# A change to a kernel

A Trainium2 kernel in raw Bass. Each change is traced through the code before it is run; then its result is given, and at the end why.

## The inputs

The reference program's inputs, by name, type and shape:

~~~text
L0_attn_x: float32 [16, 512, 128]
L0_attn_qkv_w: float32 [128, 128]
L0_attn_temp: float32 [16, 1]
L0_attn_out_w: float32 [128, 128]
L0_attn_out_b: float32 [128]
L0_ffn_W1: float32 [4, 128, 512]
L0_ffn_b1: float32 [4, 512]
L0_ffn_W2: float32 [4, 512, 128]
L0_ffn_b2: float32 [4, 128]
L0_ffn_Wg: float32 [128, 4]
L0_ffn_bg: float32 [4]
L1_attn_w_qkv: float32 [128, 384]
L1_attn_w_proj: float32 [128, 128]
L1_attn_b_proj: float32 [128]
L1_ffn_expert_sel: float32 [32, 128]
L1_ffn_keys: float32 [32, 128, 64]
L1_ffn_values: float32 [32, 64, 128]
~~~

## The kernel

This version passes the check below. Parts that the changes do not touch are left out, as marked.

~~~python
from contextlib import ExitStack
import numpy as np
import concourse.bass as bass
from concourse import mybir
ALU = mybir.AluOpType
ACT = mybir.ActivationFunctionType
AXX = mybir.AxisListType.X
F32 = mybir.dt.float32
F32R = mybir.dt.float32r
BF16 = mybir.dt.bfloat16
FP16 = mybir.dt.float16
P = 128
D = 128
BATCH, SEQ = 16, 512
BLK = SEQ // P
TILES = BATCH
PAIRS = TILES // 2
HEADS, HD = 16, 8
E0, FF0 = 4, 512
FB0 = FF0 // P
E1, FF1 = 32, 64
FB1 = E1 * FF1 // P
PER1 = P // FF1
TOP1 = 4
LEAD = 4
RING1 = 8
BIG = 3.0e38
LN_EPS = 1e-5
GROUPS, HPG = 4, 4
# ... lines 30 to 36 stand in the diff
KIND = (0, 1, 0, 3, 4, 3)
HP = 2
def token_constants():
    c = {}
    c["ident"] = np.eye(P, dtype=np.float32)
    s = np.zeros((P, E0, P), np.float32)
    for e in range(E0):
        s[e, e, :] = 1
    c["sel_expert"] = s.reshape(P, -1)
    s = np.zeros((P, FB1, P), np.float32)
    for part in range(3):
        for e in range(E1):
            s[part * E1 + e, e // PER1, (e % PER1) * FF1:(e % PER1 + 1) * FF1] = 1
# ... lines 50 to 54 left out
    for j in range(HPG):
        small[32 * j + 3 * HD, 10] = 1
    for ch in range(P):
        small[ch, 16 + ch // HD] = 1
# ... lines 59 to 61 left out
    for ch in range(P):
        s[ch // HD, ch] = 1
    c["head_rows"] = s
    s = np.zeros((P, GROUPS, 4, P), np.float32)
    for g in range(GROUPS):
        for j in range(HPG):
            for d in range(HD):
                ch, r = (HPG * g + j) * HD + d, 32 * j + d
                s[ch, g, 0, r] = s[ch, g, 0, r + HD] = 1
                s[ch, g, 1, r + 2 * HD] = 1
                s[ch, g, 2, r] = s[ch, g, 2, r + 2 * HD] = 1
                s[ch, g, 3, r + HD] = 1
    c["stack"] = s.reshape(P, -1)
    theta = (np.float32(1.0) / np.float32(10000.0) ** (np.arange(0, HD, 2, dtype=np.float32) / np.float32(HD))
             * np.float32(3.0)).astype(np.float32)
    ang = (np.arange(SEQ, dtype=np.float32)[:, None] * theta[None, :]).astype(np.float32)
    cos, sin = np.cos(ang.astype(np.float64)), np.sin(ang.astype(np.float64))
    col = np.arange(SEQ)
    pos = BLK * (col % P) + col // P
    ch = np.arange(P) % HD
# ... lines 82 to 85 left out
def macaron(nc, x_in, w, const, out):
    whole = ExitStack()
    with whole:
        def sem(name):
            return whole.enter_context(nc.semaphore(name))
        def persistent(name, shape, dt=F32):
            return whole.enter_context(nc.sbuf_tensor(name, shape, dt))
        ps = whole.enter_context(nc.psum_tensor("ps", [P, 8, 512], F32))
# ... lines 94 to 103 left out
        xnT = persistent("xnT", [P, SEQ])
        xnT_hl = [persistent(f"xnT_hl{b}", [P, 2, SEQ], F32R) for b in range(2)]
# ... lines 106 to 110 left out
        def early_sb(name, shape, dt=F32):
            return early.enter_context(nc.sbuf_tensor(name, shape, dt))
# ... lines 113 to 126 left out
        onehotT = [early_sb(f"onehotT{b}", [P, SEQ], BF16) for b in range(2)]
# ... lines 128 to 130 left out
        temp_b = early_sb("temp_b", [P, HEADS])
        temp_ind = early_sb("temp_ind", [P, HEADS])
# ... lines 133 to 138 left out
        def ffn0_sb(name, shape, dt=F32):
            return ffn0_own.enter_context(nc.sbuf_tensor(name, shape, dt))
        x_masked = [ffn0_sb(f"x_masked{b}", [P, E0, 2, SEQ], F32R) for b in range(2)]
        g32 = ffn0_sb("g32", [P, FB0, SEQ])
        g_hi = ffn0_sb("g_hi", [P, FB0, SEQ], F32R)
        g_lo = ffn0_sb("g_lo", [P, FB0, SEQ], F32R)
        ffn0_own.close()
        att0_own = ExitStack()
        def att0_sb(name, shape, dt=F32):
            return att0_own.enter_context(nc.sbuf_tensor(name, shape, dt))
        w32 = [att0_sb(f"w32_{b}", [P, SEQ]) for b in range(4)]
        wsq = [att0_sb(f"wsq{b}", [P, SEQ]) for b in range(4)]
        norm2 = att0_sb("norm2", [P, 1])
        inv2 = att0_sb("inv2", [P, 1])
        norm_ind = att0_sb("norm_ind", [P, HEADS])
        smax = att0_sb("smax", [P, BLK])
        sexp = att0_sb("sexp", [P, BLK, HEADS])
        ssum = att0_sb("ssum", [P, BLK])
        pi = [att0_sb(f"pi{b}", [P, BLK, P]) for b in range(2)]
        piT = att0_sb("piT", [P, SEQ])
        pi_rows = att0_sb("pi_rows", [P, SEQ])
        pi_sum = att0_sb("pi_sum", [P, 1])
        prod = att0_sb("prod", [P, SEQ])
        dots = att0_sb("dots", [P, 4])
        outT = att0_sb("outT", [P, SEQ])
        att0_own.close()
        early.close()
        def ffn1_memory():
            with ExitStack() as own:
                def sb(name, shape, dt=F32):
                    return own.enter_context(nc.sbuf_tensor(name, shape, dt))
                m = dict(
# ... lines 171 to 174 left out
                    gateT=[sb(f"gateT{b}", [P, SEQ], BF16) for b in range(2)],
                    relu=sb("relu", [P, 4, SEQ]), m32=sb("m32", [P, RING1, SEQ]),
                    hi=sb("hi", [P, RING1, SEQ], F32R), lo=sb("lo", [P, RING1, SEQ], F32R),
                    yT=sb("yT", [P, SEQ]))
            return m
        ffn1_mem = ffn1_memory()
        late = ExitStack()
        def late_sb(name, shape, dt=F32):
            return late.enter_context(nc.sbuf_tensor(name, shape, dt))
        w_qk = late_sb("w_qk", [P, 4, 2, P], F32R)
        w_v = late_sb("w_v", [P, P])
        w_o = late_sb("w_o", [P, P])
        out_b1 = late_sb("out_b1", [P, D])
        stack_sel = late_sb("stack_sel", [P, GROUPS, 4, P], F32R)
        cos_t = late_sb("cos_t", [P, SEQ])
        sin_t = late_sb("sin_t", [P, SEQ])
# ... lines 191 to 200 stand in the diff
        prob = late_sb("prob", [P, HP, BLK, SEQ])
        prob_lo = late_sb("prob_lo", [P, HP, BLK, SEQ], FP16)
        v32 = late_sb("v32", [P, BLK, D])
        vrest = late_sb("vrest", [P, 2, BLK, D])
        v_parts = [late_sb(f"v_parts{b}", [P, BLK, HEADS, VC], BF16) for b in range(2)]
        o_sum = late_sb("o_sum", [P, HPG * BLK, HD])
        o_rcp = late_sb("o_rcp", [P, HPG * BLK])
        o_all = late_sb("o_all", [P, BLK, D])
        oT = late_sb("oT", [P, SEQ])
        late.close()
        x_first, x_rest, w_in, stage_free = sem("x_first"), sem("x_rest"), sem("w_in"), sem("stage_free")
        consts, setup = sem("consts"), sem("setup")
# ... lines 213 to 216 left out
        def sig(ph, name):
            ph = KIND[ph]
            if (ph, name) not in signals:
                signals[ph, name] = sem(f"{name}_{ph}")
            return signals[ph, name]
# ... lines 222 to 270 left out
        PASS1, PASS2, OB, MISC = 0, 2, 6, 7
        def prob_hi(s):
            return prob[:, s].bitcast(BF16).rearrange("p b (n two) -> p b n two", two=2)[:, :, :, 1]
        def wide(bank, rows=P, dt=F32):
            v = ps[0:rows, bank, :]
            return v if dt == F32 else v.bitcast(dt)
        def rows4(bank):
            return ps[:, bank, :].rearrange("p (b n) -> p b n", b=BLK)
# ... lines 279 to 326 left out
        def _(pool):
# ... lines 328 to 360 left out
            for ph in range(3):
                if ph == 1:
                    for b in range(2):
                        last = pool.memset(pi[b][:], 0.0)
                    last.then_inc(sig(1, "zeroed"), 1)
# ... lines 366 to 373 left out
            for ph in (3, 4, 5):
                if ph in FFN1_PH:
# ... lines 376 to 378 left out
                    last.then_inc(sig(ph, "zeroed"), 1)
                    over_tiles(pool, ph, *low_parts(ph, m))
                else:
                    def bias(t):
# ... lines 383 to 400 left out
                    def value_rest(t, p, i):
                        pool.wait_ge(sig(4, "v_part"), t * 2 + i + 1)
                        parts = v_parts[p][:, :, :, HD * i:HD * i + HD]
                        cur = v32 if i == 0 else vrest[:, 0]
                        pool.tensor_tensor(vrest[:, i].rearrange("p b (h d) -> p b h d", d=HD),
                                           cur[:].rearrange("p b (h d) -> p b h d", d=HD), parts,
                                           ALU.subtract).then_inc(sig(4, "v_rest"), 1)
                    def step4(t, p, h, more):
# ... lines 409 to 411 left out
                        if h == 3 and more:
                            bias(n)
                        if h in (6, 8) and more:
                            rope_sum(n, h // 8)
                        pool.wait_ge(sig(4, "prob"), t * 2 * HEADS + 2 * h + 2)
                        s, kb = h % HP, slice(BLK - POOL_KB, BLK)
                        pool.tensor_tensor(prob_lo[:, s, kb], prob[:, s, kb], prob_hi(s)[:, kb],
                                           ALU.subtract).then_inc(sig(4, "lo_pool"), 1)
                        if h == 4 and more:
                            x_low(n, q)
                        if h in (7, 8) and more:
                            rope_low(n, q, h - 7)
                        if h in (9, 12) and more:
# ... lines 425 to 431 stand in the diff
                        bias(t)
                        x_low(t, p)
# ... lines 434 to 440 stand in the diff
                            step4(t, p, h, True)
                    def body4(t, p, more):
                        for h in range(EARLY, HEADS):
                            step4(t, p, h, more)
                        if more:
                            for h in range(EARLY):
                                step4(t + 1, 1 - p, h, two_more(t))
                    over_tiles(pool, 4, head4, body4)
                barrier(pool, ph + 1)
        @block.scalar
        def _(act):
            def copy(o, i):
                return act.activation(o, i, ACT.Copy)
            def transposed(ph, t, p):
                act.wait_ge(sig(ph, "tr"), t + 1)
                copy(xnT[:], wide(TR)).then_inc(sig(ph, "xnT"), 1)
                copy(xnT_hl[p][:, 0, :], wide(TR)).then_inc(sig(ph, "x_hi"), 1)
            def ffn0(ph):
                def hot(t, p):
                    act.wait_ge(sig(ph, "hotT"), t + 1)
                    src = wide(SM, dt=BF16)[0:3 * E0, 512:1024]
# ... lines 462 to 467 left out
                def body(t, p, more):
                    for fb in range(FB0):
                        act.wait_ge(sig(ph, "h"), t * FB0 + fb + 1)
                        act.activation(g32[:, fb, :], wide(H0 + fb % 2), ACT.Gelu).then_inc(sig(ph, "gelu"), 1)
# ... lines 472 to 478 left out
            def ffn1(ph):
# ... lines 480 to 483 left out
                def gateT(t, p):
                    act.wait_ge(sig(ph, "gT"), t + 1)
                    copy(m["gateT"][p][0:3 * E1, :], wide(TR, dt=BF16)[0:3 * E1, 0:512])\
# ... lines 487 to 490 left out
                def y_out(t):
                    act.wait_ge(sig(ph, "y"), t + 1)
                    copy(m["yT"][:], wide(Y1)).then_inc(sig(ph, "yT"), 1)
                def step(t, p, fb, more, before=None):
                    act.wait_ge(sig(ph, "h"), t * FB1 + fb + 1)
                    act.activation(m["relu"][:, fb % 4, :], wide(h1_bank[fb]), ACT.Relu)\
# ... lines 497 to 499 left out
                    elif before is not None:
                        high(before, FB1 - 1)
# ... lines 502 to 507 left out
                def head(t, p):
                    transposed(ph, t, p)
                    sigmoid(t, p)
                    act.wait_ge(sig(ph, "zeroed"), 1 + FIRST[ph] // TILES)
# ... lines 512 to 514 left out
                def body(t, p, more):
                    for fb in range(LEAD, FB1):
                        step(t, p, fb, more)
                    if more:
                        for fb in range(LEAD):
                            if fb == LEAD - 1:
                                y_out(t)
                            step(t + 1, 1 - p, fb, True, before=t)
# ... lines 523 to 526 left out
            def attention0():
                ph = 1
                def step(t, k, here):
                    if here(0):
                        act.wait_ge(sig(ph, "piT"), t + 1)
                        copy(piT[:], wide(PT)).then_inc(sig(ph, "piT_sb"), 1)
# ... lines 533 to 537 left out
                    if here(0):
                        act.wait_ge(sig(ph, "pi_rows"), t + 1)
                        act.activation(pi_rows[:], wide(PR), ACT.Copy, accum_out=pi_sum[:])\
                           .then_inc(sig(ph, "pi_sum"), 1)
                    if here(2):
                        act.wait_ge(sig(ph, "w"), t + 3)
                        a = (k + 2) % 4
                        act.activation(wsq[a][:], wide(WT), ACT.Square, accum_out=norm2[:])\
                           .then_inc(sig(ph, "wsq"), 1)
                        copy(w32[a][:], wide(WT)).then_inc(sig(ph, "w32"), 1)
                three_deep(act, step)
            def attention1():
                ph = 4
                one_row = small[:, 10:11]
# ... lines 552 to 564 stand in the diff
                    copy(xnT_hl[p][:, 0, :], wide(MISC)).then_inc(sig(ph, "x_hi"), 1)
                def head_b(t, p):
                    act.wait_ge(sig(ph, "v"), t + 1)
                    copy(v32[:], rows4(MISC)).then_inc(sig(ph, "v32"), 1)
                    part(t, p, 0)
                def part(t, p, i):
                    if i > 0:
                        act.wait_ge(sig(ph, "v_rest"), 2 * t + i)
                    else:
                        act.wait_ge(sig(ph, "v32"), t + 1)
                    src = v32 if i == 0 else vrest[:, i - 1]
                    copy(v_parts[p][:, :, :, HD * i:HD * i + HD], src[:].rearrange("p b (h d) -> p b h d", d=HD))\
                        .then_inc(sig(ph, "v_part" if i < 2 else "v_parts"), 1)
                def rope_high(t, p, a):
                    act.wait_ge(sig(ph, "rope_sum"), t * 2 + a + 1)
                    copy(qk_hl[p][:, a, 0], rope[:, 2]).then_inc(sig(ph, "qk_hi"), 1)
                def exps(t, h):
                    s = h % HP
                    for half in range(2):
                        act.wait_ge(sig(ph, "st"), t * 2 * HEADS + 2 * h + half + 1)
                        b0 = PASS2 + 2 * half
                        act.activation(prob[:, s, 2 * half:2 * half + 2, :], ps[:, b0:b0 + 2, :], ACT.Exp,
                                       scale=SCALE).then_inc(sig(ph, "prob"), 1)
                def project(t):
                    act.wait_ge(sig(ph, "oT"), t + 1)
                    copy(oT[:], wide(MISC)).then_inc(sig(ph, "oT_sb"), 1)
                def step(t, p, h, more, before=None):
# ... lines 592 to 598 stand in the diff
                            project(before)
                    if h == 3:
                        queries(t, 1, q_sh[:, 1, :], "qsh")
# ... lines 602 to 608 stand in the diff
                        queries(t, 2, q_sh[:, 0, :], "qsh")
                    if h in (7, 8) and more:
                        rope_high(n, q, h - 7)
# ... lines 612 to 618 stand in the diff
                        queries(t, 3, q_sh[:, 1, :], "qsh")
# ... lines 620 to 626 stand in the diff
                        part(n, q, 2)
                    if h == 15 and more:
                        queries(n, 0, q_sh[:, 0, :], "qsh")
                def head(t, p):
                    head_a(t, p)
                    head_b(t, p)
                    for a in range(2):
# ... lines 634 to 643 stand in the diff
                        step(t, p, h, True)
                def body(t, p, more):
                    for h in range(EARLY, HEADS):
                        step(t, p, h, more)
                    if more:
                        for h in range(EARLY):
                            step(t + 1, 1 - p, h, two_more(t), before=t)
                    else:
                        project(t)
                over_tiles(act, ph, head, body)
            ffn0(0)
            barrier(act, 1)
# ... lines 656 to 666 left out
        def _(dve):
# ... lines 668 to 689 left out
            def normalise(ph, t, part):
# ... lines 691 to 700 left out
                else:
                    dve.wait_ge(sig(ph, "rstd"), t + 1)
                    for b in range(BLK):
                        last = dve.tensor_scalar(xn[:, b, :], x_block(ph, t, b),
                                                 meanvar[:, b, 0:1], rstd[:, b:b + 1],
                                                 ALU.subtract, ALU.mult)
# ... lines 707 to 710 left out
            def bias_parts():
# ... lines 712 to 720 left out
                for k in range(2):
                    once.step(dve.tensor_scalar(bias_r[:, 0, k], bias_p[:, 0, k], small[:, 3 * k:3 * k + 1],
                                                None, ALU.mult))
                    once.settle()
                    once.step(dve.scalar_tensor_tensor(out=bias_r[:, 1, k], in0=bias_p[:, 1, k],
                                                       scalar=small[:, 3 * k + 1:3 * k + 2],
                                                       in1=bias_r[:, 0, k], op0=ALU.mult, op1=ALU.add))
                    once.settle()
                    once.step(dve.scalar_tensor_tensor(out=bias_m[:, k], in0=bias_p[:, 2, k],
                                                       scalar=small[:, 3 * k + 2:3 * k + 3],
                                                       in1=bias_r[:, 1, k], op0=ALU.mult, op1=ALU.add))
# ... lines 732 to 734 left out
            def attention0_weights():
                dve.wait_ge(consts, 16 * 6)
                once.step(dve.tensor_tensor(temp_ind[:], temp_b[:], small[:, 16:16 + HEADS], ALU.mult))
# ... lines 738 to 741 left out
            def ffn0(ph):
                rc = Chain(dve, sig(ph, "route_steps"), 8)
                ac = Chain(dve, sig(ph, "add_steps"), BLK * E0)
                def route(t, p):
                    rc.tile(t)
                    dve.wait_ge(sig(ph, "lg"), t + 1)
                    lg = ps[:, SM, 0:BLK * E0].rearrange("p (b e) -> p b e", e=E0)
# ... lines 749 to 751 left out
                    rc.step(dve.tensor_reduce(best[:], logit[:], AXX, ALU.max))
# ... lines 753 to 756 left out
                    rc.step(dve.tensor_tensor(equal[:], equal[:], small[:, 6:10].unsqueeze(1).broadcast_to(bc),
                                              ALU.mult))
                    rc.settle()
                    rc.step(dve.tensor_reduce(first[:], equal[:], AXX, ALU.max))
# ... lines 761 to 764 left out
                    rc.step(dve.tensor_scalar(half_hot[p][:], logit[:], 0.5, None, ALU.mult))
# ... lines 766 to 770 left out
                def masked(t, p, e):
                    dve.wait_ge(sig(ph, "mask"), t * E0 + e + 1)
                    dve.tensor_tensor(x_masked[p][:, e], xnT_hl[p][:].bitcast(F32),
                                      wide(MASK + e % 2).unsqueeze(1).broadcast_to([P, 2, SEQ]),
                                      ALU.mult).then_inc(sig(ph, "x_masked"), 1)
# ... lines 776 to 778 left out
                def add_y(t, p, tb):
                    dve.wait_ge(sig(ph, "y"), t * BLK + tb + 1)
                    xt = x_block(ph, t, tb)
                    for e in range(E0):
                        last = dve.scalar_tensor_tensor(
                            out=xt, in0=ps[:, Y0 + tb % 2, e * D:e * D + D].unsqueeze(1),
                            scalar=half_hot[p][:, tb, e:e + 1],
                            in1=xt, op0=ALU.mult, op1=ALU.add)
# ... lines 787 to 835 left out
            def ffn1(ph):
                m = ffn1_mem
                rc = Chain(dve, sig(ph, "route_steps"), 11)
                def top(t, stage):
# ... lines 840 to 855 left out
                    if stage == 2:
# ... lines 857 to 860 left out
                        rc.step(dve.tensor_tensor(m["gate"][:], m["gate"][:], m["sig"][:], ALU.mult))
# ... lines 862 to 867 left out
                def gate_part(part):
                    rest = [m["gate"][:], m["rest"][:, 0], m["rest"][:, 1]]
                    to = m["parts"][:, :, E1 * part:E1 * part + E1]
                    rc.settle()
                    rc.step(copy(to, rest[part]))
                    if part < 2:
                        rc.settle()
                        rc.step(sub(rest[part + 1], rest[part], to))
# ... lines 876 to 880 left out
                def add_y(t):
                    dve.wait_ge(sig(ph, "y_rows"), t + 1)
                    dve.scalar_tensor_tensor(out=x_tile(ph, t), in0=rows4(TR), scalar=0.5, in1=x_tile(ph, t),
                                             op0=ALU.mult, op1=ALU.add).then_inc(sig(ph, "x_done"), 4)
                def step(t, p, fb, more, before=None):
# ... lines 886 to 888 left out
                    dve.tensor_tensor(m["m32"][:, fb % RING1], m["relu"][:, fb % 4], wide(G1 + fb % 2),
                                      ALU.mult).then_inc(sig(ph, "m"), 1)
                    if fb > 0:
                        low(t, fb - 1)
                    elif before is not None:
                        low(before, FB1 - 1)
# ... lines 895 to 906 left out
                def body(t, p, more):
                    for fb in range(LEAD, FB1):
                        step(t, p, fb, more)
                    if more:
                        for fb in range(LEAD):
                            step(t + 1, 1 - p, fb, True, before=t)
# ... lines 913 to 916 left out
            def attention0():
# ... lines 918 to 920 left out
                def scaled(t):
# ... lines 922 to 928 left out
                    hc.step(dve.tensor_scalar(norm_ind[:], temp_ind[:], inv2[:], None, ALU.mult))
                    hc.settle()
                    dve.sem_inc(sig(ph, "norm_ind"), 1)
                bc = [P, BLK, HEADS]
                def shifted(t):
                    dve.wait_ge(sig(ph, "s"), t + 1)
                    s = ps[:, SC, 0:BLK * HEADS].rearrange("p (b h) -> p b h", h=HEADS)
                    hc.step(dve.tensor_reduce(smax[:], s, AXX, ALU.max))
# ... lines 937 to 939 left out
                def softmax(t, p):
                    dve.wait_ge(sig(ph, "s_exp"), t + 1)
                    hc.step(dve.tensor_reduce(ssum[:], sexp[:], AXX, ALU.add))
# ... lines 943 to 945 left out
                    hc.step(dve.tensor_tensor(pi[p][:, :, 0:HEADS], sexp[:],
                                              ssum[:].unsqueeze(2).broadcast_to(bc), ALU.mult))
                    hc.settle()
                    dve.sem_inc(sig(ph, "pi"), 1)
                def minus_attn(t, k):
# ... lines 951 to 953 left out
                    bc_.step(dve.tensor_tensor_reduce(out=prod[:], in0=wsq[k][:], in1=pi_rows[:], scale=1.0,
                                                      scalar=0.0, op0=ALU.mult, op1=ALU.add,
                                                      accum_out=dots[:, 0:1]))
                    bc_.step(dve.tensor_scalar(dots[:, 1:2], pi_sum[:], 1e-8, -1.0, ALU.add, ALU.mult))
# ... lines 958 to 960 left out
                    bc_.step(dve.tensor_scalar(dots[:, 3:4], dots[:, 0:1], dots[:, 2:3], -1.0,
                                               ALU.mult, ALU.add))
# ... lines 963 to 965 left out
                def attended(t, k):
                    dve.wait_ge(sig(ph, "w32"), t + 1)
                    dve.scalar_tensor_tensor(out=outT[:], in0=w32[k][:], scalar=dots[:, 0:1], in1=pi_rows[:],
                                             op0=ALU.mult, op1=ALU.mult).then_inc(sig(ph, "outT"), 1)
# ... lines 970 to 1002 left out
                once.step(sub(w_qk[:, :, 1], qk_stage, w_qk[:, :, 0].bitcast(F32)))
                once.step(copy(ident_r[:], ident[:]))
                once.settle()
                dve.sem_inc(sig(4, "weights"), 1)
            def attention1():
                ph = 4
                def rotary(t, i):
                    dve.wait_ge(sig(ph, "qk"), t * 4 + i + 1)
                    if i == 2:
                        dve.wait_ge(sig(ph, "rope_sum"), t * 2 + 1)
                    dve.tensor_tensor(rope[:, i % 2], wide(MISC), (cos_t, sin_t)[i % 2][:],
                                      ALU.mult).then_inc(sig(ph, "qk_read"), 1)
# ... lines 1015 to 1027 stand in the diff
                    sub(prob_lo[:, s, kb], prob[:, s, kb], prob_hi(s)[:, kb]).then_inc(sig(ph, "lo_dve"), 1)
                def output(t, g):
                    dve.wait_ge(sig(ph, "pv"), (t * GROUPS + g + 1) * HPG)
                    o = ps[:, OB, 0:HPG * BLK * VC].rearrange("p (n c) -> p n c", c=VC)
                    dve.tensor_reduce(o_sum[:], o[:, :, 0:3 * HD].rearrange("p n (k d) -> p n d k", k=3),
                                      AXX, ALU.add)
                    dve.reciprocal(o_rcp[:], o[:, :, 3 * HD]).then_inc(sig(ph, "o_read"), 1)
                    dve.wait_ge(sig(ph, "o_read"), t * GROUPS + g + 1)
                    to = o_all[:].rearrange("p b (h d) -> p h b d", d=HD)[:, HPG * g:HPG * g + HPG]
                    src = o_sum[:].rearrange("p (j b) d -> p j b d", j=HPG)
                    rcp = o_rcp[:].rearrange("p (j b) -> p j b", j=HPG)
                    last = dve.tensor_tensor(to, src, rcp.unsqueeze(3).broadcast_to([P, HPG, BLK, HD]), ALU.mult)
                    if g == GROUPS - 1:
                        last.then_inc(sig(ph, "o_all"), 1)
                def head(t, p):
                    normalise(ph, t, 0)
                    normalise(ph, t, 1)
# ... lines 1045 to 1054 stand in the diff
                    dve.wait_ge(sig(ph, "y"), t + 1)
                    dve.wait_ge(sig(ph, "biased"), t + 1)
                    dve.tensor_tensor(x_tile(ph, t), x_tile(ph, t), rows4(MISC), ALU.add)\
                       .then_inc(sig(ph, "x_done"), 4)
                def step(t, p, h, more, before=None):
                    n = t + 1
                    if h == 1 and more:
                        normalise(ph, n, 0)
                    if h == 2 and more:
                        normalise(ph, n, 1)
                    ahead = h + AHEAD
                    if ahead < HEADS or more:
                        maxima(t + ahead // HEADS, ahead % HEADS // HPG, ahead % HPG, (0, 1))
                    if h in (6, 7, 8) and more:
                        rotary(n, {6: 0, 7: 2, 8: 3}[h])
                    if h >= 1:
                        low(t, h - 1)
                    elif before is not None:
# ... lines 1073 to 1088 stand in the diff
                    if more:
                        for h in range(EARLY):
                            step(t + 1, 1 - p, h, two_more(t), before=t)
                    else:
                        low(t, HEADS - 1)
                        output(t, GROUPS - 1)
                        add_projected(t)
                over_tiles(dve, ph, head, body)
            ffn0(0)
            attention0_weights()
            unstage(3, (flat(sel_gate[:]),))
            unstage(4, (keys_hl[:, 0], keys_hl[:, 1]))
            unstage(5, (flat(vals_hl[:, 0]), flat(vals_hl[:, 1])))
            barrier(dve, 1)
            dve.wait_ge(sig(1, "zeroed"), 1)
# ... lines 1104 to 1114 left out
        def _(pe):
# ... lines 1116 to 1124 left out
            def route(ph, t, weights, n):
                pe.wait_ge(sig(ph, "xnT"), t + 1)
                for b in range(BLK):
                    dst = ps[:, SM, b * E0:b * E0 + E0] if n == E0 else rows4(SM)[:, b, 0:n]
                    last = pe.matmul(dst, xnT[:, b * P:b * P + P], weights, start=True, stop=True)
                last.then_inc(sig(ph, "lg"), 1)
            def ffn0(ph):
                def hotT(t):
                    pe.wait_ge(sig(ph, "hot"), t + 1)
                    dst = wide(SM, dt=BF16)[0:3 * E0, 512:1024]
# ... lines 1135 to 1137 left out
                def mask(t, p, e):
# ... lines 1139 to 1142 left out
                    pe.matmul(wide(MASK + e % 2), sel_expert[:, e], onehotT[p][:], start=True, stop=True)\
                      .then_inc(sig(ph, "mask"), 1)
                def up(t, p, fb):
                    dst = wide(H0 + fb % 2)
# ... lines 1147 to 1149 left out
                    for e in range(E0):
                        if fb == 0:
                            pe.wait_ge(sig(ph, "x_masked"), t * E0 + e + 1)
                        c = slice(fb * P, fb * P + P)
# ... lines 1154 to 1156 left out
                def down(t, tb):
                    dst = wide(Y0 + tb % 2)
# ... lines 1159 to 1163 left out
                    c = slice(tb * P, tb * P + P)
# ... lines 1165 to 1205 left out
            def ffn1(ph):
                m = ffn1_mem
                def gateT(t, p):
                    pe.wait_ge(sig(ph, "gates"), t + 1)
                    for b in range(BLK):
                        last = pe.transpose(wide(TR, dt=BF16)[0:3 * E1, b * P:b * P + P], m["parts"][:, b],
                                            ident_b[:])
                    last.then_inc(sig(ph, "gT"), 1)
                def up(t, p, fb):
# ... lines 1215 to 1219 left out
                    c = slice(fb * P, fb * P + P)
                    three(wide(h1_bank[fb]), keys_hl[:, 0, c], keys_hl[:, 1, c], xnT_hl[p][:, 0],
# ... lines 1222 to 1226 left out
                    pe.matmul(wide(G1 + fb % 2), sel_gate[:, fb], m["gateT"][p][:], start=True, stop=True)\
                      .then_inc(sig(ph, "h"), 1)
                def down(t, fb):
# ... lines 1230 to 1235 left out
                    last = three(wide(Y1), vals_hl[:, 0, fb], vals_hl[:, 1, fb], m["hi"][:, s], m["lo"][:, s],
# ... lines 1237 to 1239 left out
                def step(t, p, fb, more, before=None):
                    if before is not None and fb == LEAD - 1:
                        down(before, fb - LEAD + FB1)
# ... lines 1243 to 1245 left out
                    elif before is not None and fb < LEAD - 1:
                        down(before, fb - LEAD + FB1)
# ... lines 1248 to 1264 left out
                def body(t, p, more):
                    for fb in range(LEAD, FB1):
                        step(t, p, fb, more)
                    for fb in range(LEAD):
                        if more:
                            step(t + 1, 1 - p, fb, True, before=t)
# ... lines 1271 to 1274 left out
            def attention0():
                ph = 1
                def step(t, k, here):
# ... lines 1278 to 1282 left out
                    if here(1):
                        pe.wait_ge(sig(ph, "norm_ind"), t + 2)
                        for b in range(BLK):
                            last = pe.matmul(ps[:, SC, b * HEADS:b * HEADS + HEADS],
# ... lines 1287 to 1297 left out
                    if here(0):
                        pe.wait_ge(sig(ph, "piT_sb"), t + 1)
                        pe.matmul(wide(PR), head_rows[:], piT[:], start=True, stop=True)\
                          .then_inc(sig(ph, "pi_rows"), 1)
                    if here(2):
                        pe.wait_ge(sig(ph, "x_lo"), t + 3)
                        xh = xnT_hl[k % 2]
                        three(wide(WT), qkvT_hl[:, 0], qkvT_hl[:, 1], xh[:, 0], xh[:, 1])\
                            .then_inc(sig(ph, "w"), 1)
                three_deep(pe, step)
            def attention1():
                ph = 4
                def queries(t, g, p, name):
                    s = stack_sel[:, g]
                    if g == 0:
                        pe.wait_ge(sig(ph, "qk_hl"), 2 * t + 2)
                    pe.matmul(wide(MISC), s[:, 0], qk_hl[p][:, 1, 0], start=True, stop=False)
                    last = pe.matmul(wide(MISC), s[:, 1], qk_hl[p][:, 1, 1], start=False, stop=True)
                    if name == "qsh":
                        for b in range(BLK):
                            last = pe.matmul(rows4(MISC)[:, b], shift[:, g % 2, b], ident_r[:], start=False,
                                             stop=True, skip_group_check=True)
                    last.then_inc(sig(ph, name), 1)
                def keys(t, g, p):
                    s = stack_sel[:, g]
                    if g == 0:
                        pe.wait_ge(sig(ph, "qk_hl"), 2 * t + 1)
# ... lines 1325 to 1337 stand in the diff
                        pe.wait_ge(sig(ph, "qsh_sb"), t * GROUPS + h // HPG + 1)
# ... lines 1339 to 1346 stand in the diff
                    pe.wait_ge(sig(ph, "lo_pool"), t * HEADS + h + 1)
                    pe.wait_ge(sig(ph, "lo_dve"), t * HEADS + h + 1)
                    g, s = h // HPG, h % HP
                    if h % HPG == 0 and g > 0:
                        pe.wait_ge(sig(ph, "o_read"), t * GROUPS + g)
                    if h == 0:
                        pe.wait_ge(sig(ph, "v_parts"), t + 1)
                    hi = prob_hi(s)
                    for qb in range(BLK):
                        o0 = ((h % HPG) * BLK + qb) * VC
                        dst = ps[:, OB, o0:o0 + VC]
                        c = slice(qb * P, qb * P + P)
# ... lines 1359 to 1363 left out
                def head_v(t, p):
                    pe.wait_ge(sig(ph, "x_hi"), t + 1)
                    for b in range(BLK):
                        last = pe.matmul(rows4(MISC)[:, b], xnT[:, b * P:b * P + P], w_v[:], start=True,
                                         stop=True)
                    last.then_inc(sig(ph, "v"), 1)
                def head_qk(t, p, i):
                    if i == 0:
                        pe.wait_ge(sig(ph, "x_lo"), t + 1)
                    three(wide(MISC), w_qk[:, i, 0], w_qk[:, i, 1], xnT_hl[p][:, 0], xnT_hl[p][:, 1])\
                        .then_inc(sig(ph, "qk"), 1)
                def bank_read(name, count):
                    pe.wait_ge(sig(ph, name), count)
                def attended(t):
                    pe.wait_ge(sig(ph, "o_all"), t + 1)
                    for b in range(BLK):
                        last = pe.transpose(rows4(MISC)[:, b], o_all[:, b], ident[:])
                    last.then_inc(sig(ph, "oT"), 1)
                def project(t):
                    pe.wait_ge(sig(ph, "oT_sb"), t + 1)
                    for b in range(BLK):
                        last = pe.matmul(rows4(MISC)[:, b], oT[:, b * P:b * P + P], w_o[:], start=True,
# ... lines 1386 to 1392 stand in the diff
                    if h == 0:
# ... lines 1394 to 1400 stand in the diff
                    if h == 3:
                        bank_read("qs_sb", g4 + 3)
                        shifted(t, 1, p)
                    if h == 4:
                        if more:
                            bank_read("x_hi", n + 1)
                        else:
# ... lines 1408 to 1414 stand in the diff
                        head_qk(n, q, 1)
                    if h == 7:
                        if more:
                            bank_read("qk_read", n * 4 + 3)
                        else:
                            bank_read("qs_sb", g4 + 4)
                        shifted(t, 2, p)
                    if h == 9 and more:
# ... lines 1423 to 1429 stand in the diff
                            bank_read("qs_sb", n * GROUPS + 1)
                        else:
                            bank_read("qsh_sb", g4 + 3)
                        shifted(t, 3, p)
                    if h == 12 and more:
# ... lines 1435 to 1441 stand in the diff
                        shifted(n, 0, q)
                def late_work(t, p, h, more, before):
                    n, q, g4 = t + 1, 1 - p, t * GROUPS
                    if h == 1 and before is not None:
                        bank_read("qs_sb", g4 + 3)
                        attended(before)
                    if h == 3 and more:
                        bank_read("qsh_sb", g4 + 2)
                        transpose_in(ph, n, MISC)
                    if h == 5 and more:
                        bank_read("qs_sb", g4 + 4)
                        head_qk(n, q, 0)
                    if h == 6 and more:
                        bank_read("qk_read", n * 4 + 2)
                        head_qk(n, q, 2)
                    if h == 7 and more:
                        bank_read("qsh_sb", g4 + 3)
                        head_qk(n, q, 3)
                    if h == 8 and more:
                        bank_read("qk_read", n * 4 + 4)
                        head_v(n, q)
                def step(t, p, h, more, before=None):
                    first = h == 0 and before is None
                    ahead = h + AHEAD
                    scores = ahead < HEADS or more
                    t1, g, j = t + ahead // HEADS, ahead % HEADS // HPG, ahead % HPG
                    pass2(t, h, 0, first)
                    small_work(t, p, h, more, before)
# ... lines 1470 to 1476 left out
                    elif before is not None:
                        values(before, HEADS - 1, 1 - p)
                    pass1_ahead(t, h + 1, more)
                    late_work(t, p, h, more, before)
                def pass1_ahead(t, h, more):
                    ahead = h + AHEAD
                    if ahead < HEADS or more:
                        pass1(t + ahead // HEADS, ahead % HEADS // HPG, ahead % HPG, (0, 1))
                def head(t, p):
                    transpose_in(ph, t, MISC)
                    pe.wait_ge(sig(ph, "weights"), 1)
                    head_v(t, p)
                    bank_read("v_part", 2 * t + 1)
                    head_qk(t, p, 0)
                    for i in range(1, 4):
                        bank_read("qk_read", t * 4 + i)
                        head_qk(t, p, i)
                    bank_read("qk_read", t * 4 + 4)
                    for g in range(2):
# ... lines 1496 to 1502 stand in the diff
                        if h == HPG:
                            shifted(t, 0, p)
                        pass1(t, h // HPG, h % HPG)
                    pe.wait_ge(sig(ph, "qsh_sb"), t * GROUPS + 1)
                    pass1_ahead(t, 0, True)
                    for h in range(EARLY):
                        step(t, p, h, True)
                def body(t, p, more):
                    for h in range(EARLY, HEADS):
                        step(t, p, h, more)
                    if more:
                        for h in range(EARLY):
                            step(t + 1, 1 - p, h, two_more(t), before=t)
                    else:
                        values(t, HEADS - 1, p)
# ... lines 1518 to 1532 left out
def kernel(**inputs):
# ... lines 1534 to 1537 left out
    qkv = a("L1_attn_w_qkv").reshape(D, 3, HEADS, HD // 2, 2)
    swapped = qkv[..., ::-1]
    w_qk = np.stack([qkv[:, 1], swapped[:, 1], qkv[:, 0], swapped[:, 0]], axis=1).reshape(D, 4 * P)
    data = {
# ... lines 1542 to 1546 left out
        "out_b0": a("L0_attn_out_b"), "temp": a("L0_attn_temp").reshape(HEADS),
# ... lines 1548 to 1560 left out
    out = nc.dram_tensor("out_0", (BATCH, SEQ, D), F32, kind="ExternalOutput").ap()
    const = {k[2:]: v for k, v in d.items() if k.startswith("c_")}
    weights = dict(
# ... lines 1564 to 1574 left out
        staged_late=[(const["stack"], GROUPS * 4 * P), (d["w_qk"], 4 * P)],
# ... lines 1576 to 1579 left out
~~~

## The check

Each version is built for the chip and then run in the instruction-level simulator with its race detector on. The run must end, and the outputs must be finite and agree with the reference within bounds. A version can fail by a data race, a semaphore race, a deadlock, NaN or inf, wrong values, a read of memory that it has not written, or a refusal by the build. The simulator fills memory that was never written with NaN and refuses most reads of bytes that still belong to an earlier tile. The race detector takes semaphore waits and drains, with what follows from them, as order. Queue order serves between TensorE's matmuls and transposes, except in the row-tile case below; on another engine it does not order a compute instruction's write after an earlier compute instruction's read, whatever the distance. It also counts as data races, when nothing orders them, two engines on one PSUM bank and 32-partition quadrant, reads included; two matmuls from different row tiles of one tiling mode into one bank and quadrant; and two Pool instructions in which different Q7 cores both read or both write the same 16 partitions, the cores being counted from each operand's start partition. A wait on an engine's compute instruction covers its earlier compute instructions. Most reads of SBUF or PSUM bytes last written under another tensor's name are refused, padding included.

## Change 1, to the kernel above

~~~diff
--- before.py
+++ after.py
@@ -30,7 +30,7 @@
 VC = 3 * HD + 1
 SCALE = HD ** -0.5
 POOL_FB = (2, 5, 8, 11, 14)
-POOL_KB = 2
+POOL_KB = 3
 AHEAD = 5
 EARLY = 3
 FIRST = (0, 0, TILES, 0, 0, TILES)
@@ -191,10 +191,9 @@
         rope = late_sb("rope", [P, 3, SEQ])
         qk_hl = [late_sb(f"qk_hl{b}", [P, 2, 2, SEQ], F32R) for b in range(2)]
         ident_r = late_sb("ident_r", [P, P], F32R)
-        k_pad = late_sb("k_pad", [P, HEADS, SEQ], F32R)
+        k_st = late_sb("k_st", [P, GROUPS, SEQ], F32R)
         q_st = late_sb("q_st", [P, 2, SEQ], F32R)
         q_sh = late_sb("q_sh", [P, 2, SEQ], F32R)
-        qmax = late_sb("qmax", [P, 2, HPG, BLK])
         shift = late_sb("shift", [P, 2, BLK, P], F32R)
         with ExitStack() as once_own:
             stage_l = [once_own.enter_context(nc.sbuf_tensor(f"stage_l{b}", [P, 2048], F32)) for b in range(2)]
@@ -425,7 +424,7 @@
                             value_rest(n, q, (h - 9) // 3)
                     def head4(t, p):
                         rstd_of(4)(t, p)
-                        pool.memset(shift[:].bitcast(F32), 0.0)
+                        pool.memset(shift[:].bitcast(F32), 0.0).then_inc(sig(4, "zeroed"), 1)
                         for b in range(2):
                             pool.memset(v_parts[b][:, :, :, VC - 1:VC], 1.0)
                         pool.wait_ge(sig(4, "tables"), 16 * 5)
@@ -434,7 +433,6 @@
                         for a in range(2):
                             rope_sum(t, a)
                             rope_low(t, p, a)
-                        pool.memset(k_pad[:].bitcast(F32), 0.0).then_inc(sig(4, "zeroed"), 1)
                         for i in range(2):
                             value_rest(t, p, i)
                         for h in range(EARLY):
@@ -552,13 +550,10 @@
                 def queries(t, g, dst, name):
                     act.wait_ge(sig(ph, name), t * GROUPS + g + 1)
                     copy(dst, wide(MISC)).then_inc(sig(ph, name + "_sb"), 1)
-                def key_pads(t, g):
+                def key_stack(t, g):
                     act.wait_ge(sig(ph, "ks"), t * GROUPS + g + 1)
-                    for j in range(HPG):
-                        r = slice(32 * j, 32 * j + 32)
-                        last = act.activation(k_pad[r, HPG * g + j, :], ps[r, MISC, :], ACT.Identity,
-                                              bias=one_row[r])
-                    last.then_inc(sig(ph, "k_pad"), 1)
+                    act.activation(k_st[:, g, :], wide(MISC), ACT.Identity, bias=one_row)\
+                       .then_inc(sig(ph, "k_st"), 1)
                 def head_a(t, p):
                     act.wait_ge(sig(ph, "tr"), t + 1)
                     copy(xnT[:], wide(MISC)).then_inc(sig(ph, "xnT"), 1)
@@ -592,7 +587,7 @@
                     n, q = t + 1, 1 - p
                     exps(t, h)
                     if h == 0:
-                        key_pads(t, 2)
+                        key_stack(t, 2)
                     if h == 1:
                         queries(t, 2, q_st[:, 0, :], "qs")
                         if before is not None:
@@ -602,7 +597,7 @@
                     if h == 3 and more:
                         head_a(n, q)
                     if h == 4:
-                        key_pads(t, 3)
+                        key_stack(t, 3)
                     if h == 5:
                         queries(t, 3, q_st[:, 1, :], "qs")
                     if h == 7:
@@ -612,7 +607,7 @@
                     if h == 8 and more:
                         head_b(n, q)
                     if h == 9 and more:
-                        key_pads(n, 0)
+                        key_stack(n, 0)
                     if h == 10 and more:
                         queries(n, 0, q_st[:, 0, :], "qs")
                     if h == 11:
@@ -620,7 +615,7 @@
                         if more:
                             part(n, q, 1)
                     if h == 12 and more:
-                        key_pads(n, 1)
+                        key_stack(n, 1)
                     if h == 13 and more:
                         queries(n, 1, q_st[:, 1, :], "qs")
                     if h == 14 and more:
@@ -634,10 +629,9 @@
                         rope_high(t, p, a)
                     for i in (1, 2):
                         part(t, p, i)
-                    act.wait_ge(sig(ph, "zeroed"), 1)
-                    key_pads(t, 0)
+                    key_stack(t, 0)
                     queries(t, 0, q_st[:, 0, :], "qs")
-                    key_pads(t, 1)
+                    key_stack(t, 1)
                     queries(t, 1, q_st[:, 1, :], "qs")
                     queries(t, 0, q_sh[:, 0, :], "qsh")
                     for h in range(EARLY):
@@ -1015,13 +1009,9 @@
                 def maxima(t, g, j, blocks=range(BLK)):
                     for b in blocks:
                         dve.wait_ge(sig(ph, "s1"), (t * GROUPS + g) * 16 + 4 * j + b + 1)
-                        dve.tensor_reduce(qmax[:, g % 2, j, b:b + 1], wide(PASS1 + b % 2), AXX,
-                                          ALU.max).then_inc(sig(ph, "qmax"), 1)
-                def minus_max(t, g):
-                    dve.wait_ge(sig(ph, "qmax"), (t * GROUPS + g + 1) * 16)
-                    to = shift[:, g % 2].rearrange("p b (j r) -> p b j r", r=32)[:, :, :, 3 * HD]
-                    dve.tensor_scalar(to, qmax[:, g % 2].rearrange("p j b -> p b j"), -1.0, None,
-                                      ALU.mult).then_inc(sig(ph, "shift"), 1)
+                        c = 32 * j + 3 * HD
+                        dve.tensor_reduce(shift[:, g % 2, b, c:c + 1], wide(PASS1 + b % 2), AXX,
+                                          ALU.max, negate=True).then_inc(sig(ph, "qmax"), 1)
                 def low(t, h):
                     dve.wait_ge(sig(ph, "prob"), t * 2 * HEADS + 2 * h + 1)
                     s, kb = h % HP, slice(0, BLK - POOL_KB)
@@ -1045,10 +1035,9 @@
                     attention1_weights()
                     for i in range(4):
                         rotary(t, i)
+                    dve.wait_ge(sig(ph, "zeroed"), 1)
                     for h in range(AHEAD):
                         maxima(t, h // HPG, h % HPG)
-                        if h == HPG - 1:
-                            minus_max(t, 0)
                     for h in range(EARLY):
                         step(t, p, h, True)
                 def add_projected(t):
@@ -1073,16 +1062,14 @@
                         low(before, HEADS - 1)
                     if h == 6 and more:
                         rotary(n, 1)
+                    if h == 2 and before is not None:
+                        add_projected(before)
                     if ahead < HEADS or more:
                         maxima(t + ahead // HEADS, ahead % HEADS // HPG, ahead % HPG, (2, 3))
                     if h % HPG == 0 and h > 0:
                         output(t, h // HPG - 1)
                     if h == 0 and before is not None:
                         output(before, GROUPS - 1)
-                    if h == 2 and before is not None:
-                        add_projected(before)
-                    if ahead % HPG == HPG - 1 and (ahead < HEADS or more):
-                        minus_max(t + ahead // HEADS, ahead % HEADS // HPG)
                 def body(t, p, more):
                     for h in range(EARLY, HEADS):
                         step(t, p, h, more)
@@ -1325,13 +1312,15 @@
                     pe.matmul(wide(MISC), s[:, 2], qk_hl[p][:, 0, 0], start=True, stop=False)
                     pe.matmul(wide(MISC), s[:, 3], qk_hl[p][:, 0, 1], start=False, stop=True)\
                       .then_inc(sig(ph, "ks"), 1)
+                def rows(j):
+                    return slice(32 * j, 32 * j + 32)
                 def pass1(t, g, j, blocks=range(BLK)):
                     if j == 0 and 0 in blocks:
                         pe.wait_ge(sig(ph, "qs_sb"), t * GROUPS + g + 1)
                     for b in blocks:
                         if not (isinstance(t, int) and t == g == 0 and 4 * j + b < 2):
                             pe.wait_ge(sig(ph, "qmax"), (t * GROUPS + g) * 16 + 4 * j + b - 1)
-                        pe.matmul(wide(PASS1 + b % 2), q_st[:, g % 2, b * P:b * P + P], k_pad[:, HPG * g + j],
+                        pe.matmul(wide(PASS1 + b % 2), q_st[rows(j), g % 2, b * P:b * P + P], k_st[rows(j), g],
                                   start=True, stop=True).then_inc(sig(ph, "s1"), 1)
                 def pass2(t, h, half, first=False):
                     if h % HPG == 0 and half == 0:
@@ -1339,8 +1328,8 @@
                     for b in (2 * half, 2 * half + 1):
                         if b % 2 == 0 and not first:
                             pe.wait_ge(sig(ph, "prob"), t * 2 * HEADS + 2 * h - 1 + b // 2)
-                        last = pe.matmul(wide(PASS2 + b), k_pad[:, h, b * P:b * P + P],
-                                         q_sh[:, (h // HPG) % 2], start=True, stop=True)
+                        last = pe.matmul(wide(PASS2 + b), k_st[rows(h % HPG), h // HPG, b * P:b * P + P],
+                                         q_sh[rows(h % HPG), (h // HPG) % 2], start=True, stop=True)
                         if b % 2:
                             last.then_inc(sig(ph, "st"), 1)
                 def values(t, h, p):
@@ -1386,7 +1375,7 @@
                                          stop=True)
                     last.then_inc(sig(ph, "y"), 1)
                 def shifted(t, g, p):
-                    pe.wait_ge(sig(ph, "shift"), t * GROUPS + g + 1)
+                    pe.wait_ge(sig(ph, "qmax"), (t * GROUPS + g + 1) * 16)
                     queries(t, g, p, "qsh")
                 def small_work(t, p, h, more, before):
                     n, q, g4 = t + 1, 1 - p, t * GROUPS
@@ -1394,7 +1383,7 @@
                         bank_read("qsh_sb", g4 + 1)
                         keys(t, 2, p)
                     if h == 1:
-                        bank_read("k_pad", g4 + 3)
+                        bank_read("k_st", g4 + 3)
                         queries(t, 2, p, "qs")
                     if h == 2 and before is not None:
                         project(before)
@@ -1408,7 +1397,7 @@
                             bank_read("qsh_sb", g4 + 2)
                         keys(t, 3, p)
                     if h == 5:
-                        bank_read("k_pad", g4 + 4)
+                        bank_read("k_st", g4 + 4)
                         queries(t, 3, p, "qs")
                     if h == 6 and more:
                         bank_read("qk_read", n * 4 + 1)
@@ -1423,7 +1412,7 @@
                         bank_read("v_part", n * 2 + 1)
                         keys(n, 0, q)
                     if h == 10 and more:
-                        bank_read("k_pad", n * GROUPS + 1)
+                        bank_read("k_st", n * GROUPS + 1)
                         queries(n, 0, q, "qs")
                     if h == 11:
                         if more:
@@ -1435,7 +1424,7 @@
                         bank_read("qsh_sb", g4 + 4)
                         keys(n, 1, q)
                     if h == 13 and more:
-                        bank_read("k_pad", n * GROUPS + 2)
+                        bank_read("k_st", n * GROUPS + 2)
                         queries(n, 1, q, "qs")
                     if h == 15 and more:
                         bank_read("qs_sb", n * GROUPS + 2)
@@ -1496,7 +1485,7 @@
                         if g == 1:
                             bank_read("qs_sb", t * GROUPS + 1)
                         keys(t, g, p)
-                        bank_read("k_pad", t * GROUPS + g + 1)
+                        bank_read("k_st", t * GROUPS + g + 1)
                         queries(t, g, p, "qs")
                     bank_read("qs_sb", t * GROUPS + 2)
                     for h in range(AHEAD):
~~~

### Trace

1. Hunks in order.
- `POOL_KB` goes 2 to 3: Pool subtracts blocks 1..3 of `prob_lo`, DVE block 0.
- `k_pad [P,16,512]` becomes `k_st [P,4,512]`; `qmax` (buffer) goes.
- Pool: `zeroed` is now raised by the memset of `shift`; the `k_pad` memset goes.
- ACT: four activations of 32 rows become one of 128 rows (`key_stack`), semaphore `k_st`; the wait on `zeroed` goes.
- DVE: `maxima` writes negated maxima straight into `shift`; `minus_max` goes; the head waits on `zeroed`; `add_projected` moves ahead of the second `maxima` at h=2.
- PE: `pass1` and `pass2` contract over 32 rows; `shifted` waits on `qmax`; `bank_read` names change.

2. `POOL_KB`. DVE waits `prob` >= 32t+2h+1, the first exp half (blocks 0,1), and now takes 0:1. Pool waits 32t+2h+2, both halves, and takes 1:4. All four blocks are covered without overlap. Does reuse of slot s=h%2 still hold? `exps(h)` waits `st` of `pass2(h)`, which PE issues after `values(h-2)` in step h-1, and `values` waits `lo_pool` and `lo_dve`. So the Pool and DVE readers of the old `prob` and the PE reader of the old `prob` and `prob_lo` are ahead of the new writes.

3. Arithmetic of the stack. The matrix puts head j's channels at rows 32j..32j+23, and nothing at 32j+24..31. `small[32 * j + 3 * HD, 10] = 1` makes `k_st` row 32j+24 equal 1. `q_st` has 0 there, so `pass1` gives plain scores. For `pass2`, the shift matmul gives out[r,n] = shift[n,r], hence row 32j+24 of `q_sh` is the negated maximum. The old zero pads only suppressed other heads' rows; `rows(j)` on both operands leaves them out. With h=6, `rows(2)` and group 1 agree with old `k_pad[:,6]`. `key_stack` writes every row and column that gets read, so no zero fill is needed.

4. Row tiles: do two of them meet in one bank? `pass1` with n=4j+b uses bank n%2 and waits `qmax` >= base+n-1, meaning the maximum of n-2 is finished. For g=0, j=1, b=0: n=4, wait 3, the third maximum (n=2, bank 0), which itself waited for `s1` of n=2. At j=0, b=0 of g=1: wait 15, the maximum n=14 of g=0, bank 0. Only t=g=0, n=0,1 skip the wait, and nothing in this phase wrote those banks before. The change of tile from j to j+1 is therefore ordered by semaphores.

5. `pass2`: banks 2..5. Head h waits `prob` >= 32t+2h-1 for b=0 and 32t+2h for b=2. For h=1 that is 1 and 2, the two exps of head 0, each behind its `st`. Banks 3 and 5 ride on the same waits, since each exp reads two banks. At h=0 of a later tile the count is 32t-1, the first half of head 15 before it. `first` skips only for h=0 with no `before`. `MISC` and `OB` are written with 128-row matmuls only. `PASS1` and `PASS2` banks are disjoint.

6. Operand legality. Both operands start at 32j in {0,32,64,96}, 32 rows; the Trainium skill's tensor-engine page allows row tiles at these positions. The output is 128 partitions by 512 fp32, one bank. `tensor_reduce` reads PSUM on DVE and writes one 4-byte F32R element per partition in SBUF. It is a max, so nothing accumulates in reduced precision; the old `minus_max` also rounded into F32R. The Trainium skill does not say whether `negate` takes an F32R output; the printed lines show no objection.

7. `shift` is now written early: can DVE overwrite slot g%2 while PE reads it for g-2? PE runs `shifted(t,1)` at h=3, `shifted(t,2)` at 7, `shifted(t,3)` at 11, `shifted(n,0)` at 15. The first `pass1` of group 2 is issued in step 2 (ahead 8), of group 3 in step 6, of (n,0) in step 10, of (n,1) in step 14. Group 2 needs `shifted(t,0)`, done in the head or at step 15 before; group 3 needs step 3; (n,0) needs step 7; (n,1) needs step 11. DVE waits `s1` of that pass before writing, and that wait covers PE's earlier matmuls. Every pair closes, including write after write on DVE, through the same chain.

8. Does `shifted` wait for enough? (4t+g+1)*16 is the last maximum of the group. Group 1 ends at ahead 7, DVE step 2, PE waits in step 3; groups 2, 3 and (n,0) end in steps 6, 10, 14 against 7, 11, 15. In the head, 16 maxima from heads 0..3 come before `shifted(t,0)` at h=4. No circle arises there, because the first four `pass1` calls need only `qmax` up to 14.

9. What else did the old `shift` wait cover? `minus_max` stood at the end of DVE steps 2, 6, 10, 14. At step 2 it came after `add_projected`, whose read of `MISC` must precede `shifted(t,1)` writing `MISC`. Now the 32nd `qmax` increment comes from `maxima(...,(2,3))` of step 2, and `add_projected` stands before it. So the read is still covered. `output` runs at steps 0, 4, 8, 12, never in between; the rotary reads precede the second `maxima`.

10. Can the move deadlock? `add_projected(before)` waits `y`, from PE step 2 `project`. That needs `oT_sb` from ACT step 1, from `attended` in PE step 1, from `o_all` in DVE step 0. PE step 1 also issues `pass1_ahead` for head 7 blocks 0,1, needing maxima of head 6 blocks 2,3: DVE step 1. PE's `pass2(t,2,0)` needs `exps(1)`. None needs the second `maxima` of DVE step 2. `biased` comes from much earlier. No cycle.

11. `k_st` reuse. ACT `key_stack(n,0)` at h=9 waits `ks`, raised by PE in step 9, after `pass2` of heads 0..3. `(n,1)` at 12 is after head 7; `(t,2)` at 0 and `(t,3)` at 4 are after heads 11 and 15 of the tile before. Readers: `pass1` waits `qs_sb`, whose ACT copy follows `key_stack` of the same group; `pass2` waits `qsh_sb`, later still. PE's `bank_read("k_st", ...)` counts match one increment per group.

12. Removed wait on `zeroed` in ACT. `shift` is cleared before DVE's first write by the new DVE wait, and PE reads it behind `qmax`, thus behind the memset. The `VC - 1` ones in `v_parts` are written by Pool ahead of its first `lo_pool`, and `values` waits that. `zeroed` for kind 4 gets one increment and one waiter. Space shrinks by about 24 KiB; `stage_l` and `prob` both still begin after `shift`, so their overlay is unchanged. The staging waits are in lines left out.

13. Weighing. No printed line yields a fault. The riskiest new access is the early write of `shift[:, g % 2, b, c:c + 1]`, closed by `dve.wait_ge(sig(ph, "s1"), ...)` together with PE's placement of `shifted`; next is the row-tile change in one bank, closed by the `qmax` and `prob` waits. What remains open is a builder objection to the F32R reduction or to F32R row tiles. The forecast is a pass.

Verdict before the run: it passes the check (chance of passing: 82 in 100).

### Result

The version passed the check. It also gave the right result on a Trainium2 chip.

## Why change 1 passed

A near version failed with a data race:

~~~text
PsumBankConflict: PSUM bank conflict (core 0): PE WRITE(ps) and the earlier DVE READ(ps) both use PSUM bank 7, partitions 0-31, and nothing orders them: the earlier instruction is DVE instruction #3097 and engine PE is only synchronized with DVE instructions through #3096.
Prior Instruction I-6004 : DVE TensorTensor out=[dt.float32@x_set:R[DVE_tmp_6009][[8192, 128], [1, 512]]] in=[dt.float32@x_set:R[DVE_tmp_6009][[8192, 128], [1, 512]], dt.float32@ps_set+3584:[[4096, 128], [1, 512]]] op=AluOpType.add  update:S[x_done_4]+=4
[cut]
~~~

From that version to this one:

~~~diff
--- before.py
+++ after.py
@@ -1063,4 +1063,6 @@
                     if h == 6 and more:
                         rotary(n, 1)
+                    if h == 2 and before is not None:
+                        add_projected(before)
                     if ahead < HEADS or more:
                         maxima(t + ahead // HEADS, ahead % HEADS // HPG, ahead % HPG, (2, 3))
@@ -1069,6 +1071,4 @@
                     if h == 0 and before is not None:
                         output(before, GROUPS - 1)
-                    if h == 2 and before is not None:
-                        add_projected(before)
                 def body(t, p, more):
                     for h in range(EARLY, HEADS):
~~~

The break was easiest at bank 7, `MISC`. In PE step 3 of a later tile, `shifted(t, 1, p)` writes it, while DVE step 2 reads it in `add_projected(before)`. The removed `minus_max` stood after that read and raised `shift`, so PE's old wait covered the read. PE now waits only `pe.wait_ge(sig(ph, "qmax"), (t * GROUPS + g + 1) * 16)`. The last increment of that count comes from the second `maxima` of DVE step 2, head 7, blocks 2 and 3. The other wait, on `qs_sb` at `g4 + 3`, concerns ACT.

In this version `add_projected(before)` stands above that `maxima`. A wait on an engine's compute instruction covers its earlier compute instructions, which is the check's stated rule, so the read is ordered.

The near version has the call below `maxima`. Its message names DVE TensorTensor #3097, the add with `x_done_4` += 4, reading bank 7, with PE synchronized only through #3096, likely the last `maxima` reduction. The PE write is not identified by number; it is likely the first matmul of `shifted(t, 1, p)`. The PSUM page has a TensorE write and a VectorE read on one bank and quadrant at once as a real collision, so the order matters on the chip too.

The trace in hindsight. The forecast was right. Step 9 decided it: it asked what the old `shift` wait had also covered and found the moved read. Steps 4 and 5 close the row-tile changes by `qmax` and `prob` counts, which recount correctly. Step 2 (where `values` stands in the PE step) and step 5 (`OB` written by 128-row matmuls only) rest partly on left-out lines. Steps 6 and 13 left open `negate` with an F32R output and the F32R row tiles; the build and the right result on the chip settle both for these operands.

To carry over. When a block that raised a semaphore is removed and its wait moves to an earlier increment on the same engine, list every access between the two increments that the old wait also covered, PSUM bank reads for unrelated work included.
